# A change to a kernel

A Trainium2 kernel in Tile for eight cores. Each change is traced through the code before it is run; then its result is given, and at the end why.

## The inputs

From the reference program:

~~~python
kernel_name = 'mk_seq_postln_d1_jaxref_r4_1cc643'
_drawn_inputs = setup_float32
def setup_float32(seed: int=0):
    np.random.seed(seed)
    _w = jnp.asarray
    def _L0_attn_setup():
        import jax, jax.numpy as jnp
        import numpy as np
        B, T, C = (4, 512, 256)
        H = 16
        D = C // H
        key = jax.random.key(0)
        k1, k2, k3, k4, k5 = jax.random.split(key, 5)
        s = 0.02
        return {'x': jax.random.normal(k1, (B, T, C), dtype=jnp.float32), 'Wqkv': jax.random.normal(k2, (C, 3 * C), dtype=jnp.float32) * s, 'bqkv': jnp.zeros((3 * C,), dtype=jnp.float32), 'Wout': jax.random.normal(k3, (C, C), dtype=jnp.float32) * s, 'bout': jnp.zeros((C,), dtype=jnp.float32)}
    _L0_attn_in = _L0_attn_setup()
    def _L0_ffn_setup():
        import jax, jax.numpy as jnp
        import numpy as np
        D_IN, D_HID = (256, 1024)
        def _ternary(key, shape):
            return jax.random.randint(key, shape, -1, 2).astype(jnp.float32)
        def _tlin(x, w, s):
            return jnp.einsum('bsi,oi->bso', x, w) * s
        key = jax.random.key(0)
        ks = jax.random.split(key, 12)
        inv = lambda fan: 1.0 / np.sqrt(fan).astype(np.float32)
        return {'x': jax.random.normal(ks[0], (4, 512, D_IN), dtype=jnp.float32), 'w1_w': _ternary(ks[1], (D_HID, D_IN)), 'w1_s': jax.random.uniform(ks[2], (D_HID,), dtype=jnp.float32) * inv(D_IN), 'w2_w': _ternary(ks[3], (D_HID, D_IN)), 'w2_s': jax.random.uniform(ks[4], (D_HID,), dtype=jnp.float32) * inv(D_IN), 'h1_w': _ternary(ks[5], (D_HID, D_HID)), 'h1_s': jax.random.uniform(ks[6], (D_HID,), dtype=jnp.float32) * inv(D_HID), 'h2_w': _ternary(ks[7], (D_HID, D_HID)), 'h2_s': jax.random.uniform(ks[8], (D_HID,), dtype=jnp.float32) * inv(D_HID), 'w3_w': _ternary(ks[9], (D_IN, D_HID)), 'w3_s': jax.random.uniform(ks[10], (D_IN,), dtype=jnp.float32) * inv(D_HID)}
    _L0_ffn_in = _L0_ffn_setup()
    _d = {'L0_attn_x': _L0_attn_in['x'], 'L0_attn_Wqkv': _L0_attn_in['Wqkv'], 'L0_attn_bqkv': _L0_attn_in['bqkv'], 'L0_attn_Wout': _L0_attn_in['Wout'], 'L0_attn_bout': _L0_attn_in['bout'], 'L0_ffn_w1_w': _L0_ffn_in['w1_w'], 'L0_ffn_w1_s': _L0_ffn_in['w1_s'], 'L0_ffn_w2_w': _L0_ffn_in['w2_w'], 'L0_ffn_w2_s': _L0_ffn_in['w2_s'], 'L0_ffn_h1_w': _L0_ffn_in['h1_w'], 'L0_ffn_h1_s': _L0_ffn_in['h1_s'], 'L0_ffn_h2_w': _L0_ffn_in['h2_w'], 'L0_ffn_h2_s': _L0_ffn_in['h2_s'], 'L0_ffn_w3_w': _L0_ffn_in['w3_w'], 'L0_ffn_w3_s': _L0_ffn_in['w3_s']}
    _x0 = _d['L0_attn_x']
    _d['L0_attn_x'] = jax.random.normal(jax.random.fold_in(jax.random.key(0), 1), (16, 512, 256), dtype=_x0.dtype)
    del _x0
    return _d
def setup_float32(seed=0):
    import zlib
    import numpy as np
    out = dict(_drawn_inputs(seed))
    spreads = {'L0_attn_bqkv': (0.0, 0.1), 'L0_attn_bout': (0.0, 0.1)}
    factors = {'L0_attn_Wqkv': 4.786,
     'L0_ffn_w1_w': 8.0,
     'L0_ffn_w1_s': 8.0,
     'L0_ffn_w2_w': 8.0,
     'L0_ffn_w2_s': 8.0,
     'L0_ffn_h1_w': 8.0,
     'L0_ffn_h1_s': 8.0,
     'L0_ffn_h2_w': 8.0,
     'L0_ffn_h2_s': 8.0,
     'L0_ffn_w3_w': 8.0,
     'L0_ffn_w3_s': 8.0}
    for name, (base, spread) in spreads.items():
        noise = np.random.default_rng([zlib.crc32(name.encode()), seed]).standard_normal(out[name].shape)
        drawn = base * np.exp(spread * noise) if base else spread * noise
        out[name] = jnp.asarray(drawn.astype(out[name].dtype))
    for name, factor in factors.items():
        out[name] = (out[name] * factor).astype(out[name].dtype)
    return out
def setup_inputs():
    return {k: jnp.asarray(v).astype(jnp.bfloat16) for k, v in setup_float32(0).items()}
~~~

## The kernel

This version passes the check below.

~~~python
import concourse.tile as tile
from concourse import bass, masks, mybir
BF = mybir.dt.bfloat16
F32 = mybir.dt.float32
I32 = mybir.dt.int32
ACT = mybir.ActivationFunctionType
ALU = mybir.AluOpType
AX = mybir.AxisListType
GROUPS = [list(range(8))]
LOW, HIGH = 1e-30, 1e26
def input_shard_spec():
    return {"L0_attn_x": (("core_a", "core_b", "hbm"), None, None)}
def kernel(tc, ins, outs):
    nc = tc.nc
    out = outs[0]
    with (
        tc.sbuf_pool(name="const", bufs=1) as cp,
        tc.sbuf_pool(name="work", bufs=2) as wp,
        tc.psum_pool(name="ps_s", bufs=1) as ps_s,
        tc.psum_pool(name="ps_v", bufs=1) as ps_v,
        tc.psum_pool(name="ps_m", bufs=3) as ps_m,
    ):
        Kernel(nc, tc, ins, out, cp, wp, ps_s, ps_v, ps_m).build()
class Kernel:
    def __init__(self, nc, tc, ins, out, cp, wp, ps_s, ps_v, ps_m):
        self.nc, self.tc, self.ins, self.out = nc, tc, ins, out
        self.cp, self.wp, self.ps_s, self.ps_v, self.ps_m = cp, wp, ps_s, ps_v, ps_m
    def at_bank(self, dtype=F32, cols=512):
        return self.ps_v.tile([128, cols], dtype, name="at", tag="at")
    def mm_bank(self, dtype=F32, cols=512):
        return self.ps_m.tile([128, cols], dtype, name="mm", tag="mm")
    def setup(self):
        nc, cp, ins = self.nc, self.cp, self.ins
        b = ins["L0_attn_bqkv"]
        brow = cp.tile([1, 512], BF, name="brow")
        nc.scalar.dma_start(out=brow[:], in_=b[0:512].rearrange("(o n) -> o n", o=1))
        self.one = cp.tile([1, 1], BF, name="one")
        nc.gpsimd.memset(self.one[:], 1.0)
        zero = cp.tile([128, 512], BF, name="zero")
        nc.vector.memset(zero[:], 0.0)
        self.zero = zero
        x = ins["L0_attn_x"].flatten_outer_dims() if hasattr(ins["L0_attn_x"], "flatten_outer_dims") else ins["L0_attn_x"][:, :, :].flatten_outer_dims()
        self.xT = cp.tile([128, 2, 1024], BF, name="xT")
        nc.sync.dma_start_transpose(self.xT[:], x)
        wqkv = cp.tile([128, 2, 768], BF, name="wqkv")
        rows = cp.tile([1, 768], BF, name="rows")
        nc.vector.memset(rows[:], 0.0)
        for r in range(2):
            nc.vector.tensor_copy(
                rows[:, 256 * r : 256 * r + 256].rearrange("o (h d) -> o h d", d=32)[:, :, 16 * r : 16 * r + 16],
                brow[:, 0:256].rearrange("o (h r d) -> o r h d", r=2, d=16)[:, r, :, :],
            )
        nc.vector.tensor_copy(rows[:, 512:768], brow[:, 256:512])
        nc.scalar.dma_start(out=wqkv[:], in_=ins["L0_attn_Wqkv"][:, :].rearrange("(k p) n -> p k n", p=128))
        bv = cp.tile([128, 512], BF, name="bv")
        nc.gpsimd.dma_start(out=bv[:, 0:256], in_=b[512:768].partition_broadcast(128))
        self.bv = bv
        self.w1T = cp.tile([128, 2, 1024], BF, name="w1T")
        self.w2T = cp.tile([128, 2, 1024], BF, name="w2T")
        self.h1T = cp.tile([128, 8, 1024], BF, name="h1T")
        self.h2T = cp.tile([128, 8, 1024], BF, name="h2T")
        w3T = cp.tile([128, 8, 256], BF, name="w3T")
        for t, n in ((self.w1T, "w1_w"), (self.w2T, "w2_w"), (self.h1T, "h1_w"), (self.h2T, "h2_w"), (w3T, "w3_w")):
            nc.sync.dma_start_transpose(t[:], ins["L0_ffn_" + n][:, :])
        self.x_sb = cp.tile([128, 2, 4, 256], BF, name="x_sb")
        nc.gpsimd.dma_start(out=self.x_sb[:], in_=x.rearrange("(b t p) c -> p b t c", p=128, b=2))
        self.wout = cp.tile([128, 2, 256], BF, name="wout")
        nc.gpsimd.dma_start(out=self.wout[:], in_=ins["L0_attn_Wout"][:, :].rearrange("(k p) n -> p k n", p=128))
        self.bo = cp.tile([128, 256], BF, name="bo")
        nc.vector.memset(self.bo[:], 0.0)
        nc.gpsimd.dma_start(out=self.bo[0:1, :], in_=ins["L0_attn_bout"][:].rearrange("(o n) -> o n", o=1))
        self.bo_all = cp.tile([128, 256], BF, name="bo_all")
        nc.sync.dma_start(out=self.bo_all[:], in_=ins["L0_attn_bout"][:].partition_broadcast(128))
        self.xb = cp.tile([128, 3, 2, 256], F32, name="xb")
        s12 = cp.tile([128, 2, 1024], BF, name="s12")
        nc.gpsimd.dma_start(out=s12[:, 0, :], in_=ins["L0_ffn_w1_s"][:].partition_broadcast(128))
        nc.gpsimd.dma_start(out=s12[:, 1, :], in_=ins["L0_ffn_w2_s"][:].partition_broadcast(128))
        srow = cp.tile([16, 128], BF, name="srow")
        for i, n in enumerate(("h1_s", "h2_s")):
            nc.gpsimd.dma_start(out=srow[8 * i : 8 * i + 8, :], in_=ins["L0_ffn_" + n][:].rearrange("(m p) -> m p", p=128))
        s3 = cp.tile([128, 256], BF, name="s3")
        nc.gpsimd.dma_start(out=s3[:], in_=ins["L0_ffn_w3_s"][:].partition_broadcast(128))
        self.wq = cp.tile([128, 2, 16, 32], BF, name="wq")
        nc.vector.memset(self.wq[:], 0.0)
        for r in range(2):
            nc.vector.tensor_copy(
                self.wq[:, :, 8 * r : 8 * r + 8, 16 * r : 16 * r + 16],
                wqkv[:, :, 0:256].rearrange("p k (h r d) -> p k r h d", r=2, d=16)[:, :, r, :, :],
            )
        self.wv = wqkv
        self.ident = cp.tile([128, 128], BF, name="ident")
        masks.make_identity(nc, self.ident[:])
        self.rows, self.srow = rows, srow
        self.bqk = cp.tile([128, 8], F32, name="bqk")
        self.sc = cp.tile([128, 2, 8], F32, name="sc")
        self.half = cp.tile([128, 2], F32, name="half")
        nc.gpsimd.memset(self.half[:], -0.5)
        self.ones_col = cp.tile([128, 1], BF, name="ones_col")
        nc.vector.memset(self.ones_col[:], 1.0)
        self.ones_row = cp.tile([128, 128], BF, name="ones_row")
        nc.gpsimd.memset(self.ones_row[:], 1.0)
        self.s12, self.s3, self.w3T = s12, s3, w3T
        self.q_all = cp.tile([128, 4, 2, 2, 2, 128], BF, name="q_all")
        self.k_all = cp.tile([128, 2, 2, 4, 128], BF, name="k_all")
        self.qT = [self.q_all[:, c, :, :, :, :] for c in range(4)]
        self.kT = [self.k_all[:, :, :, c, :] for c in range(4)]
        self.v_all = cp.tile([128, 4, 2, 2, 2, 4, 17], BF, name="v_all")
        nc.gpsimd.memset(self.v_all[:].rearrange("p c r b g j d -> p (c r b g j) d")[:, :, 16:17], 1.0)
        nc.gpsimd.tensor_copy(bv[:, 256:512], bv[:, 0:256])
        self.yT = [cp.tile([128, 2, 2, 128], BF, name=f"yT{c}") for c in range(4)]
        self.x1 = cp.tile([128, 4, 2, 256], BF, name="x1")
        self.x1T = cp.tile([128, 4, 2, 256], BF, name="x1T")
        self.rec = cp.tile([128, 8, 16], F32, name="rec")
        self.oc = cp.tile([128, 4, 2, 256], BF, name="oc")
        self.every = [cp.tile([128, 8, 2, 256], BF, name=f"every{c}") for c in range(3)]
        self.every.append([cp.tile([128, 8, 1, 256], BF, name=f"every3{b}") for b in range(2)])
    def table(self, func):
        e = self.wp.tile([1, 1], BF, name="e", tag="e", bufs=1)
        self.nc.scalar.activation(e[:], self.one[:], func)
    def warm_up(self):
        pw = self.mm_bank()
        for _ in range(145):
            self.nc.tensor.matmul(pw[:, 0:38], lhsT=self.zero[:, 0:128], rhs=self.zero[:, 0:38], start=True, stop=True)
    def keep_warm(self, n):
        pw = self.at_bank()
        for _ in range(n):
            self.nc.tensor.matmul(pw[:], lhsT=self.zero[:, 0:128], rhs=self.zero[:], start=True, stop=True)
    def bias_columns(self):
        nc = self.nc
        pb = self.at_bank()
        for m in range(6):
            nc.tensor.matmul(pb[:, m : m + 1], lhsT=self.rows[:, m * 128 : m * 128 + 128], rhs=self.one[:], start=True, stop=True)
        nc.vector.tensor_copy(self.bqk[:, 0:6], pb[:, 0:6])
    def scale_columns(self):
        nc = self.nc
        pt = self.at_bank(BF, 1024)
        nc.tensor.transpose(pt[:, 0:16], self.srow[:], self.ident[0:16, 0:16])
        nc.vector.tensor_copy(self.sc[:], pt[:, 0:16].rearrange("p (a m) -> p a m", a=2))
    def make_mask(self):
        nc = self.nc
        self.mask = self.cp.tile([128, 128], BF, name="mask")
        nc.gpsimd.memset(self.mask[:], 1.0)
        nc.gpsimd.affine_select(
            out=self.mask[:], in_=self.mask[:], pattern=[[1, 128]], compare_op=ALU.is_ge, fill=0.0, base=0, channel_multiplier=-1
        )
    def scale_up(self, i, k, eng):
        w = (self.w1T, self.w2T)[i]
        eng.tensor_tensor(w[:, k, :], w[:, k, :], self.s12[:, i, :], op=ALU.mult)
    def scale_down(self):
        nc = self.nc
        for k in range(8):
            nc.gpsimd.tensor_tensor(self.w3T[:, k, :], self.w3T[:, k, :], self.s3[:], op=ALU.mult)
    def qkv(self, c, part, act, late=False):
        nc = self.nc
        xv = self.xT[:].rearrange("p k (b t q) -> p k b t q", b=2, t=4)
        wq = self.wq[:].rearrange("p k h d -> p k (h d)")
        ps = self.mm_bank()
        if part < 4:
            w = wq[:, :, 256 * part : 256 * part + 256] if part < 2 else self.wv[:, :, 256:512]
            for i in range(2):
                for k in range(2):
                    nc.tensor.matmul(
                        ps[:, i * 256 : i * 256 + 256], lhsT=w[:, k, i * 128 : i * 128 + 128], rhs=xv[:, k, :, c, :], start=k == 0, stop=k == 1
                    )
        else:
            for b in range(2):
                for k in range(2):
                    nc.tensor.matmul(
                        ps[:, b * 256 : b * 256 + 256], lhsT=xv[:, k, b, c, :], rhs=self.wv[:, k, 512:768], start=k == 0, stop=k == 1
                    )
        def empty():
            if part == 4:
                for r in range(2):
                    nc.vector.tensor_tensor(
                        self.v_all[:, c, r, :, :, :, 0:16].rearrange("p b g j d -> p (b g) j d"),
                        ps[:].rearrange("p (a j r d) -> p r a j d", a=4, j=4, r=2)[:, r, :, :, :],
                        self.bv[:].rearrange("p (a j r d) -> p r a j d", a=4, j=4, r=2)[:, r, :, :, :],
                        op=ALU.add,
                    )
                return
            dst = self.qT[c][:, part, :, :, :] if part < 2 else self.kT[c]
            dst = dst.rearrange("p b g q -> p g b q")
            src = ps[:].rearrange("p (g b q) -> p g b q", g=2, b=2)
            if act:
                for i in range(2):
                    nc.scalar.activation(dst[:, i, :, :], src[:, i, :, :], ACT.Identity, bias=self.bqk[:, 2 * part + i : 2 * part + i + 1])
            else:
                bias = self.bqk[:, 2 * part : 2 * part + 2].unsqueeze(2).unsqueeze(3).to_broadcast([128, 2, 2, 128])
                nc.vector.tensor_tensor(dst, src, bias, op=ALU.add)
        if late:
            return empty
        empty()
    def check(self):
        nc, wp = self.nc, self.wp
        r = self.rec[:].rearrange("p t h -> p (t h)")
        low = wp.tile([128, 128], F32, name="low", tag="low", bufs=1)
        nc.vector.tensor_scalar(low[:], r, LOW, None, op0=ALU.is_ge)
        both = wp.tile([128, 128], F32, name="both", tag="both", bufs=1)
        nc.vector.scalar_tensor_tensor(both[:], r, HIGH, low[:], op0=ALU.is_le, op1=ALU.mult)
        num = wp.tile([128, 1], F32, name="num", tag="num", bufs=1)
        nc.vector.tensor_reduce(num[:], both[:], axis=AX.X, op=ALU.add)
        nb = wp.tile([128, 1], BF, name="nb", tag="nb", bufs=1)
        nc.vector.tensor_copy(nb[:], num[:])
        self.nb = nb
    def check_sum(self):
        nc, wp = self.nc, self.wp
        ps = self.at_bank()
        nc.tensor.matmul(ps[0:1, 0:1], lhsT=self.nb[:], rhs=self.ones_col[:], start=True, stop=True)
        cnt = wp.tile([1, 1], I32, name="cnt", tag="cnt", bufs=1)
        nc.vector.tensor_copy(cnt[:], ps[0:1, 0:1])
        self.cnt = cnt
    def with_max(self, qs, ks, cm):
        nc, wp = self.nc, self.wp
        wide = wp.tile([128, 4, 32], BF, name="wide", tag="wide", bufs=1)
        nc.vector.memset(wide[:], 0.0)
        neg = wp.tile([128, 4], F32, name="neg", tag="neg", bufs=1)
        for j in range(4):
            ps = self.mm_bank()
            nc.tensor.matmul(
                ps[:], lhsT=qs[32 * j : 32 * j + 32, :], rhs=ks[32 * j : 32 * j + 32, :], start=True, stop=True, tile_position=(32 * j, 0)
            )
            s = wp.tile([128, 512], F32, name="s_row", tag="th")
            nc.vector.tensor_tensor(s[:], ps[:], cm[:], op=ALU.add)
            nc.vector.tensor_reduce(neg[:, j : j + 1], s[:], axis=AX.X, op=ALU.max, negate=True)
        nc.vector.tensor_copy(wide[:, :, 0], neg[:])
        pt = self.at_bank(BF, 1024)
        nc.tensor.transpose(pt[:, 0:128], wide[:].rearrange("p j d -> p (j d)"), self.ident[:])
        qn = wp.tile([128, 128], BF, name="qn", tag="qn", bufs=1)
        nc.vector.tensor_copy(qn[:], pt[:, 0:128])
        return qn
    def scores(self, t, b, kt, late=False, masks=None, mid=None):
        nc = self.nc
        p = self.wp.tile([128, 16, 128], BF, name="pT", tag="pT", bufs=8)
        self.pT[t, b, kt] = p
        S = [self.ps_s.tile([128, 2, 512], F32, name=f"S{i}", tag=f"S{i}") for i in range(2)]
        order = [(g, j) for g in range(4) for j in range(4)]
        if t < 2:
            order.sort(key=lambda gj: gj[1] // 2)
        for n, (g, j) in enumerate(order):
            if n == 8 and mid:
                mid()
            nc.tensor.matmul(
                S[j // 2][:, j % 2, g * 128 : g * 128 + 128],
                lhsT=self.kT[kt][32 * j : 32 * j + 32, b, g % 2, :],
                rhs=self.qT[t][32 * j : 32 * j + 32, g // 2, b, g % 2, :],
                start=True, stop=True, tile_position=(32 * j, 0),
            )
        def half(i):
            pv = p[:, 8 * i : 8 * i + 8, :]
            nc.scalar.activation(pv.rearrange("p h q -> p (h q)"), S[i][:].rearrange("p j n -> p (j n)"), ACT.Exp, scale=0.25)
            if kt == t and (t, i) != (0, 1):
                mask = lambda: nc.gpsimd.affine_select(
                    out=pv, in_=pv, pattern=[[0, 8], [1, 128]], compare_op=ALU.is_ge, fill=0.0, base=0, channel_multiplier=-1
                )
                if masks is None:
                    mask()
                else:
                    masks.append(mask)
        half(0)
        if late:
            self.late = lambda: half(1)
        else:
            half(1)
    def mask_first(self, b):
        pv = self.pT[0, b, 0][:, 8:16, :]
        self.nc.vector.tensor_tensor(pv, pv, self.mask[:].unsqueeze(1).to_broadcast([128, 8, 128]), op=ALU.mult)
    def values(self, t, b):
        nc = self.nc
        acc = self.at_bank()[:, 0:272].rearrange("p (h d) -> p h d", d=17)
        pT = [self.pT.pop((t, b, kt)) for kt in range(t + 1)]
        for j in range(4):
            for g in range(4):
                h = 8 * (g % 2) + 2 * j + g // 2
                for kt in range(t + 1):
                    nc.tensor.matmul(acc[:, h, :], lhsT=pT[kt][:, 4 * j + g, :], rhs=self.v_all[:, kt, g // 2, b, g % 2, j, :], start=kt == 0, stop=kt == t)
        rec = self.rec[:, 2 * t + b, :]
        nc.vector.reciprocal(rec, acc[:, :, 16])
        y = self.wp.tile([128, 16, 16], BF, name="y", tag="y")
        nc.vector.tensor_tensor(y[:], acc[:, :, 0:16], rec.unsqueeze(2).to_broadcast([128, 16, 16]), op=ALU.mult)
        self.y[t, b] = y
    def turn(self, t, b):
        nc = self.nc
        pt = self.at_bank(BF, 1024)
        yf = self.y.pop((t, b))[:].rearrange("p h d -> p (h d)")
        for k in range(2):
            nc.tensor.transpose(pt[:, k * 128 : k * 128 + 128], yf[:, k * 128 : k * 128 + 128], self.ident[:])
        nc.vector.tensor_copy(self.yT[t][:, :, b, :], pt[:, 0:256].rearrange("p (k q) -> p k q", k=2))
    def project(self, t):
        res = None if t == 0 else self.xb[:, t - 1, :, :]
        self.finish = self.out_projection(self.yT[t], self.x_sb[:, :, t, :], self.x1[:, t, :, :], res)
    def turn_x1(self, t):
        self.transpose_x1(self.x1[:, t, :, :], self.x1T[:, t, :, :])
    def add_bias(self, t):
        self.nc.gpsimd.tensor_tensor(
            self.xb[:, t - 1, :, :], self.x_sb[:, :, t, :], self.bo_all[:].unsqueeze(1).to_broadcast([128, 2, 256]), op=ALU.add
        )
    def out_projection(self, yT, x, x1, res=None):
        nc = self.nc
        po = self.mm_bank()
        for b in range(2):
            ob = po[:, b * 256 : b * 256 + 256]
            if res is None:
                nc.tensor.matmul(ob, lhsT=self.ident[:], rhs=x[:, b, :], start=True, stop=False)
                nc.tensor.matmul(ob, lhsT=self.ones_row[:], rhs=self.bo[:], start=False, stop=False)
            for k in range(2):
                nc.tensor.matmul(ob, lhsT=yT[:, k, b, :], rhs=self.wout[:, k, :], start=res is not None and k == 0, stop=k == 1)
        return self.layernorm(po[:], x1, 2, res)
    def transpose_x1(self, x1, x1T):
        nc = self.nc
        pt = self.at_bank(BF, 1024)
        for b in range(2):
            for k in range(2):
                nc.tensor.transpose(pt[:, k * 256 + b * 128 : k * 256 + b * 128 + 128], x1[:, b, k * 128 : k * 128 + 128], self.ident[:])
        nc.vector.tensor_copy(x1T, pt[:, 0:512].rearrange("p (k n) -> p k n", k=2))
    def layernorm(self, ps, dst, nb=2, res=None):
        nc, wp = self.nc, self.wp
        st = wp.tile([128, 2, 6], F32, name="st", tag="st")
        ag = wp.tile([128, 2, 2], F32, name="ag", tag="ag")
        rs = wp.tile([128, 2], F32, name="rs", tag="rs")
        z = ps.rearrange("p (b n) -> p b n", b=nb)
        if res is not None:
            zs = wp.tile([128, 2, 256], F32, name="z", tag="th")
            nc.vector.tensor_tensor(zs[:], z, res, op=ALU.add)
            z = zs[:]
        for b in range(nb):
            nc.vector.bn_stats(st[:, b, :], z[:, b, :])
        for b in range(nb):
            nc.vector.bn_aggr(ag[:, b, :], st[:, b, :])
        ve = wp.tile([128, 2], F32, name="ve", tag="ve")
        nc.vector.tensor_scalar(ve[:, 0:nb], ag[:, 0:nb, 1], 1e-5, None, op0=ALU.add)
        nc.gpsimd.tensor_tensor(rs[:, 0:nb], ve[:, 0:nb], self.half[:, 0:nb], op=ALU.pow)
        def finish():
            for b in range(nb):
                nc.vector.tensor_scalar(dst[:, b, :], z[:, b, :], ag[:, b, 0:1], rs[:, b : b + 1], op0=ALU.subtract, op1=ALU.mult)
        return finish
    def ffn1(self, c, mp, between=None):
        nc = self.nc
        if mp == 0:
            self.h0 = self.wp.tile([128, 8, 256], BF, name="h0", tag="h0", bufs=1)
        if c == 3:
            ps = [self.mm_bank()[:], self.ps_s.tile([128, 2, 512], F32, name=f"S{mp % 2}", tag=f"S{mp % 2}")[:, 0, :]]
        else:
            ps = [self.mm_bank()[:], self.mm_bank()[:]]
        for i, w in enumerate((self.w1T, self.w2T)):
            for n in range(2):
                m = 2 * mp + n
                for k in range(2):
                    nc.tensor.matmul(ps[i][:, n * 256 : n * 256 + 256], lhsT=w[:, k, m * 128 : m * 128 + 128], rhs=self.x1T[:, c, k, :], start=k == 0, stop=k == 1)
            if i == 0:
                a = self.gate_half(ps[0]) if c < 3 else self.gate(ps[0])
                if between:
                    between()
        dst = self.h0[:, 2 * mp : 2 * mp + 2, :].rearrange("p m n -> p (m n)")
        if c < 3:
            self.gate_product(dst, ps[1], a)
        else:
            nc.vector.tensor_tensor(dst, ps[1], a, op=ALU.mult)
    def gate(self, p1):
        a = self.wp.tile([128, 512], F32, name="gate_a", tag="a")
        self.nc.scalar.activation(a[:], p1, ACT.Silu)
        return a[:]
    def gate_half(self, p1, n=512):
        nc, wp = self.nc, self.wp
        th = wp.tile([128, 512], F32, name="gate_t", tag="th")
        nc.scalar.activation(th[:, 0:n], p1, ACT.Tanh, scale=0.5)
        a = wp.tile([128, 512], F32, name="gate_a", tag="a")
        nc.vector.scalar_tensor_tensor(a[:, 0:n], th[:, 0:n], 1.0, p1, op0=ALU.add, op1=ALU.mult)
        return a
    def gate_product(self, dst, p2, a, n=512):
        self.nc.vector.scalar_tensor_tensor(dst, p2, 0.5, a[:, 0:n], op0=ALU.mult, op1=ALU.mult)
    def hidden(self, si, mp, mid=None, between=None, late=False, at=7):
        nc = self.nc
        src, w = ((self.h0, self.h1T), (self.h1, self.h2T))[si]
        if mp == 0:
            dst = self.hidden_tile(si)
            if si == 0:
                self.h1 = dst
            else:
                self.hg = dst
        dst = (self.h1, self.hg)[si]
        ps = self.mm_bank()
        for i in range(2):
            m = 2 * mp + i
            for k in range(8):
                nc.tensor.matmul(ps[:, i * 256 : i * 256 + 256], lhsT=w[:, k, m * 128 : m * 128 + 128], rhs=src[:, k, :], start=k == 0, stop=k == 7)
                if i == 0 and k == at and mid:
                    mid()
        if between:
            between()
        def acts():
            for i in range(2):
                m = 2 * mp + i
                nc.scalar.activation(dst[:, m, :], ps[:, i * 256 : i * 256 + 256], ACT.Gelu, scale=self.sc[:, si, m : m + 1])
        if late:
            return acts
        acts()
    def hidden_half(self, b, mp):
        nc = self.nc
        ps = self.mm_bank()
        for i in range(2):
            m = 2 * mp + i
            for k in range(8):
                nc.tensor.matmul(
                    ps[:, i * 128 : i * 128 + 128], lhsT=self.h2T[:, k, m * 128 : m * 128 + 128], rhs=self.h1[:, k, b * 128 : b * 128 + 128], start=k == 0, stop=k == 7
                )
        for i in range(2):
            m = 2 * mp + i
            nc.scalar.activation(self.hg[:, m, b * 128 : b * 128 + 128], ps[:, i * 128 : i * 128 + 128], ACT.Gelu, scale=self.sc[:, 1, m : m + 1])
    def hidden_halves(self, b, n):
        nc = self.nc
        banks = [self.mm_bank() for _ in range(n - 1)] + [self.ps_s.tile([128, 2, 512], F32, name="S0", tag="S0")[:, 0, :]]
        def part(mp, i, ks):
            m = 2 * mp + i
            for k in ks:
                nc.tensor.matmul(
                    banks[mp][:, i * 128 : i * 128 + 128], lhsT=self.h2T[:, k, m * 128 : m * 128 + 128], rhs=self.h1[:, k, b * 128 : b * 128 + 128], start=k == 0, stop=k == 7
                )
        for mp in range(n):
            part(mp, 0, range(6))
        for mp in range(n):
            part(mp, 0, (6, 7))
            part(mp, 1, range(8))
            for m in (2 * mp, 2 * mp + 1):
                i = m % 2
                nc.scalar.activation(self.hg[:, m, b * 128 : b * 128 + 128], banks[mp][:, i * 128 : i * 128 + 128], ACT.Gelu, scale=self.sc[:, 1, m : m + 1])
    def hidden_tile(self, si):
        return self.wp.tile([128, 8, 256], BF, name="hh", tag=f"hh{si}", bufs=1)
    def rows_matmul(self, hg, x1, b, dst):
        nc = self.nc
        if x1 is not None:
            nc.tensor.matmul(dst, lhsT=self.ident[:], rhs=x1[:, b, :], start=True, stop=False)
        for k in range(8):
            nc.tensor.matmul(dst, lhsT=hg[:, k, b * 128 : b * 128 + 128], rhs=self.w3T[:, k, :], start=x1 is None and k == 0, stop=k == 7)
    def ship(self, c):
        self.send(c, self.every[c], self.oc[:, c, :, :])
        ov = self.out.rearrange("r (t p) f -> t p r f", p=128)[c]
        self.nc.sync.dma_start(out=ov, in_=self.every[c][:].rearrange("p r b f -> p (r b) f"))
    def ship_half(self, b):
        ov = self.out.rearrange("(r b) (t p) f -> b t p r f", p=128, b=2)[b, 3]
        n = 128 if b == 0 else 64
        for i, p in enumerate(range(0, 128, n)):
            self.send(3 + b + i, self.every[3][b][p : p + n, :, :, :], self.oc[p : p + n, 3, b : b + 1, :])
        for p in range(0, 128, n):
            self.nc.sync.dma_start(out=ov[p : p + n], in_=self.every[3][b][p : p + n, :, :, :].rearrange("p r b f -> p (r b) f"))
    def redo(self, h1, hg):
        nc, tc, wp = self.nc, self.tc, self.wp
        cm = wp.tile([128, 4, 512], BF, name="cm", tag="pT", bufs=8)
        nc.gpsimd.memset(cm[:], 0.0)
        nc.gpsimd.affine_select(
            out=cm[:], in_=cm[:], pattern=[[128, 4], [-1, 512]], compare_op=ALU.is_ge, fill=-3.0e38, base=0, channel_multiplier=1
        )
        mk = wp.tile([128, 7, 128], BF, name="mk", tag="h0", bufs=1)
        nc.gpsimd.memset(mk[:], 0.0)
        nc.gpsimd.affine_select(
            out=mk[:], in_=mk[:], pattern=[[128, 7], [1, 128]], compare_op=ALU.is_ge, fill=-3.0e38, base=-384, channel_multiplier=-1
        )
        qf = self.q_all[:].rearrange("p c r b g q -> p (c r b g) q")
        kf = self.k_all[:].rearrange("p b g c q -> p (b g c) q")
        vf = self.v_all[:].rearrange("p c r b g j d -> p (c r b g) (j d)")
        scr = [wp.tile([128, 4, 512], BF, name="scr", tag="pT", bufs=8) for _ in range(3)]
        kall, yr, yc, xs = (scr[0][:, i, :] for i in range(4))
        yr = yr.rearrange("p (g n) -> p g n", g=8)
        yc = yc.rearrange("p (b g n) -> p b g n", b=2, g=2)
        xs, x1, x1T, o = (a.rearrange("p (b n) -> p b n", b=2) for a in (xs, scr[1][:, 0, :], scr[1][:, 1, :], scr[1][:, 2, :]))
        self.wm = scr[2][:, 0:2, :].rearrange("p a (k n) -> p (a k) n", n=128)
        with tc.For_i(0, 4, 1) as t:
            with tc.For_i(0, 2, 1) as r, tc.For_i(0, 4, 1) as bg:
                qs = wp.tile([128, 128], BF, name="qs", tag="qs", bufs=1)
                nc.vector.tensor_copy(qs[:], qf[:, bass.ds(t * 8 + r * 4 + bg, 1), :].rearrange("p o q -> p (o q)"))
                nc.vector.tensor_copy(kall[:].rearrange("p (c q) -> p c q", c=4), kf[:, bass.ds(bg * 4, 4), :])
                cs = wp.tile([128, 512], BF, name="cs", tag="a")
                nc.vector.tensor_copy(cs[:], cm[:, bass.ds(t, 1), :].rearrange("p o n -> p (o n)"))
                nm = self.with_max(qs, kall, cs)
                tot = wp.tile([128, 4, 17], F32, name="tot", tag="tot", bufs=1)
                nc.vector.memset(tot[:], 0.0)
                with tc.For_i(0, 4, 1) as kt:
                    ks = wp.tile([128, 128], BF, name="ks", tag="ks2", bufs=1)
                    vs = wp.tile([128, 68], BF, name="vs", tag="vs", bufs=1)
                    mc = wp.tile([128, 128], BF, name="mc", tag="mc", bufs=1)
                    nc.vector.tensor_copy(ks[:], kf[:, bass.ds(bg * 4 + kt, 1), :].rearrange("p o q -> p (o q)"))
                    nc.vector.tensor_copy(vs[:], vf[:, bass.ds(kt * 8 + r * 4 + bg, 1), :].rearrange("p o n -> p (o n)"))
                    nc.vector.tensor_copy(mc[:], mk[:, bass.ds(t + 3 - kt, 1), :].rearrange("p o q -> p (o q)"))
                    S = [self.ps_s.tile([128, 2, 512], F32, name=f"S{i}", tag=f"S{i}") for i in range(2)]
                    for j in range(4):
                        nc.tensor.matmul(
                            S[j // 2][:, j % 2, 0:128], lhsT=ks[32 * j : 32 * j + 32, :], rhs=qs[32 * j : 32 * j + 32, :],
                            start=True, stop=False, tile_position=(32 * j, 0),
                        )
                        nc.tensor.matmul(
                            S[j // 2][:, j % 2, 0:128], lhsT=self.ones_row[32 * j : 32 * j + 32, :], rhs=nm[32 * j : 32 * j + 32, :],
                            start=False, stop=True, tile_position=(32 * j, 0),
                        )
                    s = wp.tile([128, 4, 128], F32, name="s_redo", tag="th")
                    m = mc[:].unsqueeze(1).to_broadcast([128, 2, 128])
                    for i in range(2):
                        nc.vector.tensor_tensor(s[:, 2 * i : 2 * i + 2, :], S[i][:, :, 0:128], m, op=ALU.add)
                    p = wp.tile([128, 4, 128], BF, name="p_redo", tag="p_redo", bufs=1)
                    nc.scalar.activation(p[:].rearrange("p j q -> p (j q)"), s[:].rearrange("p j q -> p (j q)"), ACT.Exp, scale=0.25)
                    acc = self.at_bank()[:, 0:68].rearrange("p (j d) -> p j d", d=17)
                    for j in range(4):
                        nc.tensor.matmul(acc[:, j, :], lhsT=p[:, j, :], rhs=vs[:, 17 * j : 17 * j + 17], start=True, stop=True)
                    nc.vector.tensor_tensor(tot[:], tot[:], acc, op=ALU.add)
                rec = wp.tile([128, 4], F32, name="rec_redo", tag="rec_redo", bufs=1)
                nc.vector.reciprocal(rec[:], tot[:, :, 16])
                yg = wp.tile([128, 4, 16], BF, name="yg", tag="yg", bufs=1)
                nc.vector.tensor_tensor(yg[:], tot[:, :, 0:16], rec[:].unsqueeze(2).to_broadcast([128, 4, 16]), op=ALU.mult)
                nc.vector.tensor_copy(yr[:, bass.ds(r * 4 + bg, 1), :], yg[:].rearrange("p j d -> p (j d)").unsqueeze(1))
            yT = wp.tile([128, 2, 2, 128], BF, name="yT_redo", tag="yT_redo", bufs=1)
            pt = self.at_bank(BF, 1024)
            yv = yr[:].rearrange("p (r b g) (j d) -> p r b g j d", r=2, b=2, j=4)
            ycv = yc[:].rearrange("p b g (j r d) -> p r b g j d", j=4, r=2)
            for r in range(2):
                for b in range(2):
                    nc.vector.tensor_copy(ycv[:, r, b, :, :, :], yv[:, r, b, :, :, :])
            for k in range(2):
                for b in range(2):
                    col = 256 * k + 128 * b
                    nc.tensor.transpose(pt[:, col : col + 128], yc[:, b, k, :], self.ident[:])
            nc.vector.tensor_copy(yT[:].rearrange("p k b q -> p (k b q)"), pt[:, 0:512])
            nc.vector.tensor_copy(xs[:], self.x_sb[:].rearrange("p b t n -> p t b n")[:, bass.ds(t, 1), :, :].rearrange("p o b n -> p (o b) n"))
            self.out_projection(yT, xs, x1[:])()
            self.transpose_x1(x1[:], x1T[:])
            nc.vector.tensor_copy(self.x1[:, bass.ds(t, 1), :, :], x1[:].unsqueeze(1))
            nc.vector.tensor_copy(self.x1T[:, bass.ds(t, 1), :, :], x1T[:].unsqueeze(1))
        h0 = wp.tile([128, 8, 256], BF, name="h0", tag="h0", bufs=1)
        with tc.For_i(0, 3, 1) as c:
            nc.vector.tensor_copy(x1[:], self.x1[:, bass.ds(c, 1), :, :].rearrange("p o b n -> p (o b) n"))
            nc.vector.tensor_copy(x1T[:], self.x1T[:, bass.ds(c, 1), :, :].rearrange("p o b n -> p (o b) n"))
            with tc.For_i(0, 8, 1) as m:
                ps = self.mm_bank()
                for i, w in enumerate((self.w1T, self.w2T)):
                    wm = self.weight_block(w, m, 2)
                    for k in range(2):
                        nc.tensor.matmul(ps[:, 256 * i : 256 * i + 256], lhsT=wm[:, k, :], rhs=x1T[:, k, :], start=k == 0, stop=k == 1)
                hm = wp.tile([128, 256], BF, name="hm", tag="hm", bufs=1)
                self.gate_product(hm[:], ps[:, 256:512], self.gate_half(ps[:, 0:256], 256), 256)
                nc.vector.tensor_copy(h0[:, bass.ds(m, 1), :], hm[:].unsqueeze(1))
            for si, (src, w, dst) in enumerate(((h0, self.h1T, h1), (h1, self.h2T, hg))):
                with tc.For_i(0, 8, 1) as m:
                    ps = self.mm_bank()
                    wm = self.weight_block(w, m, 8)
                    for k in range(8):
                        nc.tensor.matmul(ps[:, 0:256], lhsT=wm[:, k, :], rhs=src[:, k, :], start=k == 0, stop=k == 7)
                    sm = wp.tile([128, 1], F32, name="sm", tag="sm", bufs=1)
                    nc.vector.tensor_copy(sm[:], self.sc[:, si, bass.ds(m, 1)])
                    hm = wp.tile([128, 256], BF, name="hm", tag="hm", bufs=1)
                    nc.scalar.activation(hm[:], ps[:, 0:256], ACT.Gelu, scale=sm[:])
                    nc.vector.tensor_copy(dst[:, bass.ds(m, 1), :], hm[:].unsqueeze(1))
            ps = self.mm_bank()
            for b in range(2):
                self.rows_matmul(hg, x1, b, ps[:, 256 * b : 256 * b + 256])
            self.layernorm(ps[:], o)()
            nc.vector.tensor_copy(self.oc[:, bass.ds(c, 1), :, :], o[:].unsqueeze(1))
    def weight_block(self, w, m, nk):
        wm = self.wm
        wv = w[:].rearrange("p k (m n) -> p m k n", n=128)
        self.nc.vector.tensor_copy(wm[:, 0:nk, :], wv[:, bass.ds(m, 1), :, :].rearrange("p o k n -> p (o k) n"))
        return wm
    def send(self, i, dst, src):
        cc = self.cc
        inc = cc.remote_dma_broadcast_einops(dst[:], src, remote_sem=cc.sems[i], repeat="R p b f -> S p R b f")
        cc.wait_inc(cc.sems[i], inc, acquire=[dst[:]])
    def build(self):
        nc, tc = self.nc, self.tc
        self.pT, self.y, self.rest = {}, {}, []
        self.h1 = self.hg = None
        self.setup()
        Q, U, V, T, P, X, F = self.qkv, self.scores, self.values, self.turn, self.project, self.turn_x1, self.ffn1
        H1, H2 = (lambda *parts: [self.hidden(0, m) for m in parts]), (lambda *parts: [self.hidden(1, m) for m in parts])
        def Wa(c):
            self.wps = self.at_bank()
            self.rows_matmul(self.hg, None, 0, self.wps[:, 0:256])
        def Wb(c):
            self.rows_matmul(self.hg, None, 1, self.wps[:, 256:512])
            self.wfinish = self.layernorm(self.wps[:], self.oc[:, c, :, :], 2, self.x1[:, c, :, :])
        def N():
            self.finish()
        def Z():
            self.wfinish()
        E = mybir.EngineType
        with tc.manual_schedule(engines={E.Activation, E.Pool, E.PE, E.DVE}):
            self.table(ACT.Exp)
            self.warm_up()
            self.bias_columns()
            self.make_mask()
            for part in (0, 2, 1, 4):
                Q(0, part, part < 2)
            Q(1, 0, False)
            U(0, 0, 0)
            Q(1, 2, False)
            Q(1, 1, False)
            self.mask_first(0)
            U(0, 1, 0, mid=lambda: self.rest.append(Q(2, 0, True, True)))
            self.rest.pop()()
            V(0, 0)
            self.mask_first(1)
            k2 = Q(2, 2, False, True)
            U(1, 0, 0)
            T(0, 0)
            self.scale_up(1, 1, nc.gpsimd)
            self.scale_up(1, 0, nc.gpsimd)
            self.scale_up(0, 0, nc.vector)
            V(0, 1)
            v1 = Q(1, 4, False, True)
            T(0, 1)
            self.scale_up(0, 1, nc.vector)
            k2()
            U(1, 0, 1, masks=(masks := []))
            P(0)
            q2 = Q(2, 1, False, True)
            v1()
            U(1, 1, 0)
            self.keep_warm(2)
            v2 = Q(2, 4, False, True)
            N()
            for m in masks:
                m()
            X(0)
            q2()
            v2()
            F(0, 0, lambda: U(1, 1, 1, True))
            F(0, 1, lambda: self.late())
            Q(3, 0, False)
            F(0, 2, lambda: U(2, 0, 0, True))
            self.scale_columns()
            F(0, 3, lambda: self.late())
            Q(3, 1, False)
            Q(3, 2, False)
            U(2, 0, 1)
            shared = [e[:] for e in self.every[:3]] + [e[:] for e in self.every[3]]
            with tc.collective(replica_groups=GROUPS, shared_outs=shared, sems=6) as cc:
                self.cc = cc
                acts = self.hidden(0, 0, None, lambda: U(2, 0, 2), True)
                self.add_bias(1)
                self.scale_down()
                self.add_bias(2)
                self.add_bias(3)
                self.hidden(0, 1, None, lambda: (U(2, 1, 0), acts(), V(1, 0)))
                self.hidden(0, 2, lambda: T(1, 0))
                V(1, 1)
                self.hidden(0, 3, lambda: T(1, 1))
                P(1)
                N()
                U(2, 1, 1)
                H2(0)
                self.hidden(1, 1, lambda: X(1))
                self.hidden(1, 2, lambda: V(2, 0))
                Q(3, 4, False)
                H2(3)
                T(2, 0)
                F(1, 0)
                F(1, 1, lambda: Wa(0))
                self.table(ACT.Exp)
                F(1, 2, lambda: U(2, 1, 2, True))
                F(1, 3, lambda: self.late())
                Wb(0)
                U(3, 0, 0)
                self.hidden(0, 0, None, lambda: U(3, 0, 1))
                Z()
                H1(1)
                V(2, 1)
                H1(2)
                T(2, 1)
                H1(3)
                P(2)
                U(3, 0, 2)
                N()
                acts = self.hidden(1, 0, None, None, True)
                self.hidden(1, 1, lambda: U(3, 0, 3), acts, at=5)
                X(2)
                H2(2, 3)
                F(2, 0)
                F(2, 1, lambda: Wa(1))
                self.table(ACT.Exp)
                F(2, 2, lambda: U(3, 1, 0, True))
                F(2, 3, lambda: self.late())
                Wb(1)
                U(3, 1, 1)
                acts = self.hidden(0, 0, None, lambda: U(3, 1, 2), True)
                Z()
                self.hidden(0, 1, None, lambda: (U(3, 1, 3), acts(), V(3, 0)))
                self.hidden(0, 2, lambda: T(3, 0), lambda: V(3, 1))
                self.hidden(0, 3, lambda: T(3, 1), lambda: (self.check(), P(3)))
                self.check_sum()
                N()
                H2(0, 1)
                count = nc.values_load(self.cnt[0:1, 0:1], min_val=0, max_val=128 * 128)
                with tc.If(count < 128 * 128, preferred_fallthrough_block=False):
                    self.redo(self.h1, self.hg)
                self.table(ACT.Gelu)
                H2(2)
                X(3)
                H2(3)
                self.ship(0)
                self.ship(1)
                self.table(ACT.Silu)
                F(3, 0)
                F(3, 1)
                Wa(2)
                F(3, 2)
                F(3, 3)
                self.table(ACT.Gelu)
                Wb(2)
                H1(0)
                Z()
                self.ship(2)
                H1(1, 2, 3)
                self.hg = self.hidden_tile(1)
                def last(b):
                    ps = self.mm_bank()
                    self.rows_matmul(self.hg, self.x1[:, 3, :, :], b, ps[:, 0:256])
                    self.layernorm(ps[:, 0:256], self.oc[:, 3, b : b + 1, :], 1)()
                    self.ship_half(b)
                self.hidden_halves(0, 3)
                self.hidden_half(0, 3)
                self.hidden_half(1, 0)
                last(0)
                for m in range(1, 4):
                    self.hidden_half(1, m)
                last(1)
~~~

## The check

Each version is built for the chip and then run in the instruction-level simulator with its race detector on. The run must end, and the outputs must be finite and agree with the reference within bounds. A version can fail by a data race, a semaphore race, a deadlock, NaN or inf, wrong values, a read of memory that it has not written, or a refusal by the build. The simulator fills memory that was never written with NaN and refuses most reads of bytes that still belong to an earlier tile. Tile gives a tile its slot at its first write; tiles of one tag take their slots in the order in which the code first writes them, while other ready work may be reordered; a deadlock over slots is found when the kernel is built.

## Change 1, to the kernel above

~~~diff
--- before.py
+++ after.py
@@ -326,9 +326,7 @@
             nc.vector.bn_stats(st[:, b, :], z[:, b, :])
         for b in range(nb):
             nc.vector.bn_aggr(ag[:, b, :], st[:, b, :])
-        ve = wp.tile([128, 2], F32, name="ve", tag="ve")
-        nc.vector.tensor_scalar(ve[:, 0:nb], ag[:, 0:nb, 1], 1e-5, None, op0=ALU.add)
-        nc.gpsimd.tensor_tensor(rs[:, 0:nb], ve[:, 0:nb], self.half[:, 0:nb], op=ALU.pow)
+        nc.gpsimd.tensor_scalar(rs[:, 0:nb], ag[:, 0:nb, 1], 1e-5, -0.5, op0=ALU.add, op1=ALU.pow)
         def finish():
             for b in range(nb):
                 nc.vector.tensor_scalar(dst[:, b, :], z[:, b, :], ag[:, b, 0:1], rs[:, b : b + 1], op0=ALU.subtract, op1=ALU.mult)
~~~

### Trace

1. The diff has one hunk, in `layernorm`. It removes the tile `ve` (pool `work`, tag `ve`, `[128, 2]` F32, two slots), the Vector add of 1e-5 into it, and the Pool `tensor_tensor` with `op=ALU.pow` against `self.half`. It adds one Pool `tensor_scalar` that reads `ag[:, 0:nb, 1]`, adds 1e-5, raises to -0.5 and writes `rs[:, 0:nb]`. PSUM banks, explicit semaphores and loop indices are untouched.

2. Values. Before: `ve = var + 1e-5`, then `rs = ve ** half`, where `nc.gpsimd.memset(self.half[:], -0.5)` fills the exponent. After: op0 is add with 1e-5, op1 is pow with -0.5, applied in that order: `(var + 1e-5) ** -0.5`. With variance 1.0 both give about 0.999995. Could the operand order of pow turn round, giving `(-0.5) ** x`? The finish line `op0=ALU.subtract, op1=ALU.mult` with `ag[:, b, 0:1]` computes z minus mean, so the tensor is the left operand; for pow the base is then the sum. A bn_aggr variance is nonnegative, so the base is at least about 1e-5 and the result at most about 316. No NaN arises here.

3. Shapes. `ag` is `[128, 2, 2]`; `ag[:, 0:nb, 1]` is `[128, nb]` with element step 2 (8 bytes). For nb=2 it reads words 1 and 3 of each partition; for nb=1 (in `last`) word 1 only. `rs[:, 0:nb]` is `[128, nb]`. The shapes match in both cases. The removed Vector `tensor_scalar` took this same view, and the new instruction's operand is fp32 at a 4-byte-aligned start, as the Trainium skill's SBUF page requires. Who writes the bytes? `nc.vector.bn_aggr(ag[:, b, :], st[:, b, :])` writes words 0..1 for b=0 and 2..3 for b=1, so every word read has been written.

4. Is the engine legal? The operands are `ag` and `rs`, both from `wp`, an SBUF pool. The Trainium skill's PSUM page bars GpSimd from PSUM, and neither operand lies there. The statistics read `z`, which may be PSUM, but on Vector. Pow already runs on Pool in `tensor_tensor`; is it admissible as op1 of a Pool `tensor_scalar`? The GPSIMD page names no such restriction for elementwise work, but does not list this form either. The immediates 1e-5 and -0.5 are ordinary fp32 scalars. A builder refusal remains a small residual question, with no printed line pointing to it.

5. Ordering. Previously the chain was Vector bn_aggr, Vector add, Pool pow, Vector finish. Now Pool waits directly on bn_aggr and finish waits on Pool through `rs`. Tile tracks RAW through tile accesses, and `ag` is a pool tile, so the cross-engine wait is generated. Is there a WAR on `ag`? Its slot rotates every second call under tag `ag`, bufs=2; the release depends on all accessors, including the new Pool read. Finish also reads `ag` on Vector after `rs`, so that read is later still than the Pool read.

6. Deadlock under `manual_schedule`. Pool order around the first call: `P(0)` occurs after `scale_up` on gpsimd and after `U(1, 0, 1, masks=...)`, whose masks are deferred until after `N()`. The new Pool instruction stands exactly where pow stood. It needs the Vector bn_aggr, which is earlier in Vector order than the removed add; nothing new is awaited from later work. `Wb(0)` to `Z()` and `P(2)` to `N()` similarly keep their places. At most `wfinish` and one `finish` overlap: between `Wb(0)` and `Z()` comes no `P`, so two slots of `ag` and `rs` suffice.

7. `redo` calls `layernorm` inside `For_i` loops under `tc.If`. Removing `ve` there removes one tile and a Vector instruction from the loop body. `self.out_projection(yT, xs, x1[:])()` and `self.layernorm(ps[:], o)()` finish at once, so Pool and Vector exchange data inside one iteration as before.

8. Leftovers. `ve` has no other reader. `self.half` is still written by its memset and never read; a written, unread constant leaves nothing unwritten for others. SBUF use falls.

9. Neighbours on Pool. A read of `ag` covers the same partition in each core's own 16, so no cross-core partition dependence appears between consecutive Pool instructions. The Vector shared-port lock costs time only.

10. Weighing: no race, slot cycle, unwritten byte or value change emerges. The riskiest new access is Pool's strided read of `ag[:, 0:nb, 1]`, closed by the bn_aggr lines that write it in SBUF. The remaining doubt is a build rule for pow in that Pool form. The forecast is a pass.

Verdict before the run: it passes the check (chance of passing: 87 in 100).

### Result

The version was refused by the build.

~~~text
AssertionError: tensor_scalar on nc.gpsimd: op0=add and op1=pow must each be one of bypass, add, subtract, mult, max, min, is_equal, is_gt, is_ge, is_le, is_lt, the Pool engine's TENSOR_SCALAR op set (neuron-cc: NCC_IXCG966 "Instruction engine check failed (Pool)"; a bit-vector op pair is a Vector-engine-only form there, NCC_IBIR766). not_equal and the bit-vector ops run on nc.vector.tensor_scalar; divide, pow, mod and abs_max on neither engine's tensor_scalar
~~~

## Trying a fix

The message refuses the pair op0=add, op1=pow on nc.gpsimd: add is in the printed Pool TENSOR_SCALAR set, pow is not, and pow is allowed on neither engine's tensor_scalar. The pair stands in the one line that change 1 added to layernorm, so moving that line to nc.vector would be refused too. Step 4 left this form as a small doubt. The passing kernel raised to the power with nc.gpsimd.tensor_tensor against self.half, which change 1 left filled with -0.5. A repair can supply the add in an allowed form and the power through tensor_tensor, without bringing back ve or the Vector add. Both can stay on Pool, with rs holding the sum. The other tensor_scalar lines, in check and finish, use only is_ge, subtract and mult.

~~~diff
--- before.py
+++ after.py
@@ -327,5 +327,6 @@
         for b in range(nb):
             nc.vector.bn_aggr(ag[:, b, :], st[:, b, :])
-        nc.gpsimd.tensor_scalar(rs[:, 0:nb], ag[:, 0:nb, 1], 1e-5, -0.5, op0=ALU.add, op1=ALU.pow)
+        nc.gpsimd.tensor_scalar(rs[:, 0:nb], ag[:, 0:nb, 1], 1e-5, None, op0=ALU.add)
+        nc.gpsimd.tensor_tensor(rs[:, 0:nb], rs[:, 0:nb], self.half[:, 0:nb], op=ALU.pow)
         def finish():
             for b in range(nb):
~~~

Add alone is in the printed Pool set, and tensor_tensor with pow on Pool already passed. The second instruction reads and rewrites rs at the same elements, as scale_down does with w3T; Tile orders it after the first, and finish after it. No tile is added. The risk is an unseen build rule on the lone Pool add, or a changed order elsewhere that exposes a second fault. Both look small, so a pass is expected. Chance of passing: 93 in 100.

The patched version passed the check.

The run confirms that the build takes a lone `add` in a Pool `tensor_scalar`, that `pow` still works in `tensor_tensor`, and that rewriting `rs` in place passes the check; the patched version was not run on a chip. The patch cures the fault and adds no wait beyond its own data needs. It gives up the fusion into one instruction, but keeps `ve` and the Vector add out.

## Why change 1 failed

The rule comes from the message: each op of a `tensor_scalar` must be in the op set of that instruction on its engine, and operand shapes, slots and values play no part. Before the change, the lines were protected by their split: the `tensor_scalar` did only the add, and `pow` was the op of a `tensor_tensor` with the exponent tile `self.half`, a different instruction form.

On a chip. The build refuses this version, so no program exists and nothing reaches a chip.

The trace in hindsight. Step 4 went wrong. It asked the right question, "is it admissible as op1 of a Pool `tensor_scalar`?", and then let it go with "A builder refusal remains a small residual question, with no printed line pointing to it". It gave too much weight to a `pow` accepted in a Pool `tensor_tensor`, which is a different instruction form.

The printed code gave a hint: the kernel kept a constant tile, `self.half`, only to feed `pow` through `tensor_tensor`, beside a `tensor_scalar` that did just the add. The other printed `tensor_scalar` lines use `subtract`, `mult` or `is_ge`. Knowledge of the op set decides the case, and the message prints it.

Step 8 holds: after the change nothing reads `self.half`, which had been the exponent operand of the accepted form; the patched version reads it again. Step 10 named the strided read of `ag` as the riskiest new access and kept the build rule for `pow` only as a remaining doubt, although that was the real risk. The patched version keeps that strided read on Pool and passes. The forecast of a pass for change 1 was false.

To carry over. When a change adds or alters a `tensor_scalar`, as by fusing two instructions into one, or moves it to another engine, check each of its ops against the op set of that instruction on that engine; `pow` accepted in a Pool `tensor_tensor` does not show that a `tensor_scalar` takes it.
